# A change to a kernel

A Trainium2 kernel in raw Bass. Each change is traced through the code before it is run; then its result is given, and at the end why.

## The inputs

The reference program's inputs, by name, type and shape:

~~~text
L0_attn_x: float32 [2, 2048, 512]
L0_attn_Wq: float32 [512, 2048]
L0_attn_Wk: float32 [512, 2048]
L0_attn_Wv: float32 [512, 2048]
L0_attn_Wa: float32 [512, 16]
L0_attn_ba: float32 [16]
L0_attn_Wb: float32 [512, 16]
L0_attn_bb: float32 [16]
L0_attn_Wg: float32 [512, 2048]
L0_attn_Wo: float32 [2048, 512]
L0_attn_qcw: float32 [2048, 4]
L0_attn_qcb: float32 [2048]
L0_attn_kcw: float32 [2048, 4]
L0_attn_kcb: float32 [2048]
L0_attn_vcw: float32 [2048, 4]
L0_attn_vcb: float32 [2048]
L0_attn_ln_w: float32 [128]
L0_attn_ln_b: float32 [128]
L0_ffn_topk_idx: int32 [2, 256, 4]
L0_ffn_topk_weight: float32 [2, 256, 4]
L0_ffn_gate_weight: float32 [16, 352, 512]
L0_ffn_up_weight: float32 [16, 352, 512]
L0_ffn_down_weight: float32 [16, 512, 352]
~~~

## The kernel

This version passes the check below. Parts that the changes do not touch are left out, as marked.

~~~python
from contextlib import ExitStack
import concourse.bass as bass
import concourse.mybir as mybir
F32 = mybir.dt.float32
F32R = mybir.dt.float32r
I32 = mybir.dt.int32
ALU = mybir.AluOpType
ACT = mybir.ActivationFunctionType
P = 128
B, T, HID = 2, 2048, 512
H, D = 16, 128
KS = 4
NT = B * T
KC = HID // P
C = 128
G = 4
GT = G * C
GROUPS = T // GT
NG = NT // GT
NH = B * H
E, I, TOPK = 16, 352, 4
IC = [(0, 128), (128, 128), (256, 96)]
S_K = float(D) ** -0.5
EPS = 1e-5
SB = 8
LEVELS = [8, 16]
STEPS = 19
CHAIN = {1: 0, 2: 1, 4: 2, 5: 3, 7: 4, 8: 5, 10: 6, 11: 7, 13: 8, 14: 9, 16: 10, 17: 11}
PIECES = [len(range(-(-48 * i // (2 * STEPS)), -(-48 * (i + 1) // (2 * STEPS)))) for i in range(2 * STEPS)]
A_AT, T8_AT = 0, 4
SOLVE_AT = {17: (0, 2), 18: (2, 4), 0: (4, 6), 1: (6, 7)}
MT_AT = {6: 0, 9: 1}
TT_AT = {7: 0, 10: 1}
Y32_AT, T32_AT, Y64_AT, T64_AT = 13, 14, 16, 17
L_AT, BASE_AT, DECAY_AT = 12, 16, 8
MASK_AT = {14: 0, 15: 1}
STEP_PER = 1 + 2 * len(LEVELS)
LATE_PER = 4
SOLVE_PER = 2 * (SB - 1)
BUILT = 9 + 5 * len(LEVELS)
CONV_AT = {6: (0, 0), 7: (0, 1), 8: (0, 2), 11: (1, 0), 12: (1, 1), 13: (1, 2), 16: (2, 0), 17: (2, 1), 18: (2, 2)}
def wait(eng, sem, value):
    if isinstance(value, int) and value <= 0:
        return
    eng.wait_ge(sem, value)
def fixed(eng, value, most):
    return value if isinstance(value, int) else eng.snap(eng.to_reg(value), max_val=most)
def loop(eng, n, turn):
    turn(0)
    with eng.Fori(1, n) as i:
        turn(i)
def program(nc, x, Wq, Wk, Wv, Wab, bab, Wg, Wo, taps, ln_w, ln_b, topk_idx, topk_weight, gate_up, down, out):
    with ExitStack() as ctx:
        def sb(name, shape, dt=F32):
            return ctx.enter_context(nc.sbuf_tensor(name, shape, dt))
        xT_hi_d = nc.dram_tensor("xT_hi_d", (NG, P, KC, GT), F32, kind="Internal").ap()
        xT_lo_d = nc.dram_tensor("xT_lo_d", (NG, P, KC, GT), F32, kind="Internal").ap()
        alpha_d = nc.dram_tensor("alpha_d", (NG, H, GT), F32, kind="Internal").ap()
        beta_d = nc.dram_tensor("beta_d", (NG, H, GT), F32, kind="Internal").ap()
        oT_d = nc.dram_tensor("oT_d", (NH, P, T), F32, kind="Internal").ap()
# ... lines 61 to 65 left out
        bank = [ctx.enter_context(nc.psum_tensor(f"bank{i}", [P, 512], F32)) for i in range(8)]
# ... lines 67 to 70 left out
def prepare(nc, bank, ident, pow_half, moe, inputs, xT_d, gates_d):
    x_rows, Wab, bab, topk_idx, topk_weight, gate_up, down = inputs
    xT_hi_d, xT_lo_d = xT_d
    DOWN, PREP = (bank[4], bank[5], bank[2], bank[3]), bank[6:8]
    NM = len(IC)
    TT = GT // P
    with ExitStack() as ctx:
        def sb(name, shape, dt=F32):
            return ctx.enter_context(nc.sbuf_tensor(name, shape, dt))
        def sem(name):
            return ctx.enter_context(nc.semaphore(name))
# ... lines 82 to 100 left out
        stats = sb("stats", [P, TT, 6])
        mv = sb("mv", [P, TT, 2])
        veps = sb("veps", [P, TT])
        rstd = sb("rstd", [P, TT])
# ... lines 105 to 114 left out
        stats_done = sem("stats_done")
# ... lines 116 to 145 left out
        def parts(g):
            return (x_hi, x_lo) if isinstance(g, int) and g == 0 else (xT_hi, xT_lo)
# ... lines 148 to 150 left out
            def load_x(g):
                sp.dma_start(x_in[:], x_rows[bass.ds(g * GT, GT), :].rearrange("(i p) n -> p i n", p=P))\
                  .then_inc(x_loaded, 16)
            def load_expert(i):
                e = fixed(sp, i & (E - 1), E - 1)
                wait(sp, gu_lo_done, i)
                sp.dma_start(gu_raw[:], gate_up[bass.ds(e, 1)].rearrange("o (k p) n -> p (o k) n", p=P))\
                  .then_inc(gu_loaded, 16)
                wait(sp, dn_lo_done, i)
                sp.dma_start(dn_raw[:, 0:2], down[bass.ds(e, 1), 0:2 * P].rearrange("o (k p) n -> p (o k) n", p=P))\
                  .then_inc(dn_loaded, 16)
                sp.dma_start(dn_raw[0:I - 2 * P, 2], down[bass.ds(e, 1), 2 * P:I].rearrange("o p n -> (o p) n"))\
                  .then_inc(dn_loaded, 16)
            def store(g):
                hi, lo = parts(g)
                wait(sp, hi_done, g * TT + TT)
                sp.dma_start(xT_hi_d[bass.ds(g, 1)].rearrange("o p k t -> (o p) k t"), hi[:].bitcast(F32))\
                  .then_inc(xT_stored, 16)
                wait(sp, ab_done, g + 1)
                wait(sp, lo_done, g * TT + TT)
                sp.dma_start(xT_lo_d[bass.ds(g, 1)].rearrange("o p k t -> (o p) k t"), lo[:].bitcast(F32))\
                  .then_inc(xT_stored, 16)
                for part, dst in enumerate(gates_d):
                    sp.dma_start(dst[bass.ds(g, 1)].rearrange("o h t -> (o h) t"), ab[part * H:(part + 1) * H, :])\
                      .then_inc(ab_stored, 16)
# ... lines 176 to 204 left out
            def cut_low(e, q):
                wait(pool, dn_hi_done, e + 1)
                pool.tensor_tensor(dn_lo[:, q], dn_raw[:], dn_hi[:, q].bitcast(F32), ALU.subtract)\
                    .then_inc(dn_lo_done, 1)
            def deviation(g):
                wait(pool, veps_done, 2 * g + 2)
                pool.tensor_tensor(rstd[:], veps[:], pow_half[:], ALU.pow).then_inc(rstd_done, 1)
            def low(g, tiles):
                hi, lo = parts(g)
                for i in tiles:
                    cols = slice(i * P, (i + 1) * P)
                    wait(pool, hi_done, g * TT + i + 1)
                    if i == 0:
                        wait(pool, xT_stored, g * 32)
                    pool.tensor_tensor(lo[:, :, cols], xT[:, :, cols], hi[:, :, cols].bitcast(F32),
                                       ALU.subtract).then_inc(lo_done, 1)
# ... lines 221 to 257 left out
            def normalise(g):
                wait(dve, rstd_done, g + 1)
                wait(dve, turned, g * TT)
                for i in range(TT):
                    dve.tensor_scalar(xn[:, i], x_in[:, i], mv[:, i, 0:1], rstd[:, i:i + 1],
                                      ALU.subtract, ALU.mult).then_inc(xn_done, 1)
# ... lines 264 to 278 left out
            def cut_low(e, q):
                wait(dve, gu_hi_done, e + 1)
                dve.tensor_tensor(gu_lo[:, q], gu_raw[:], gu_hi[:, q].bitcast(F32), ALU.subtract)\
                   .then_inc(gu_lo_done, 1)
# ... lines 283 to 307 left out
            def cut_high(e, q):
                wait(act, gu_loaded, 16 * e + 16)
                act.activation(gu_hi[:, q], gu_raw[:], ACT.Copy).then_inc(gu_hi_done, 1)
                wait(act, dn_loaded, 32 * e + 32)
                act.activation(dn_hi[:, q], dn_raw[:], ACT.Copy).then_inc(dn_hi_done, 1)
            def take(g, tiles):
                for i in tiles:
                    if i == 0:
                        wait(act, xT_stored, g * 32)
                        wait(act, lo_done, g * TT)
                        wait(act, z_done, g)
                    cols = slice(i * P, (i + 1) * P)
                    tile = PREP[i % 2][:, :].rearrange("p (k n) -> p k n", k=KC)
                    wait(act, turned, g * TT + i + 1)
                    act.activation(xT[:, :, cols], tile, ACT.Copy)
                    act.activation(parts(g)[0][:, :, cols], tile, ACT.Copy).then_inc(hi_done, 1)
            def gates(g):
                wait(act, z_done, g + 1)
                wait(act, ab_stored, g * 32)
                act.activation(ab[:], PREP[0][0:2 * H, :], ACT.Sigmoid, bias=bab_s[:, 0:1]).then_inc(ab_done, 1)
# ... lines 328 to 351 left out
        def _(pe):
            def turn_tiles(g, tiles):
                for i in tiles:
                    wait(pe, xn_done, g * TT + i + 1)
                    wait(pe, hi_done, g * TT + i - 1)
                    if i == 0:
                        wait(pe, ab_done, g)
                    for k in range(KC):
                        last = pe.transpose(PREP[i % 2][:, k * P:(k + 1) * P], xn[:, i, k * P:(k + 1) * P], ident[:, 0])
                    last.then_inc(turned, 1)
            def gates(g):
                wait(pe, hi_done, g * TT + TT)
                for k in range(KC):
                    last = pe.matmul(PREP[0][0:2 * H, :], wab[:, k], xT[:, k], start=(k == 0), stop=(k == KC - 1))
                last.then_inc(z_done, 1)
# ... lines 367 to 370 left out
            wait(pe, lo_done, TT)
            def turn(j, group=True):
                for q in range(2):
                    e = 2 * j + q
# ... lines 375 to 414 left out
def heads(nc, bank, ident, pow_half, xT_hi_d, xT_lo_d, alpha_d, beta_d, oT_d, weights, taps, ln_w, ln_b):
    NPROJ = len(weights)
    with ExitStack() as ctx:
        def sb(name, shape, dt=F32):
            return ctx.enter_context(nc.sbuf_tensor(name, shape, dt))
        def sem(name):
            return ctx.enter_context(nc.semaphore(name))
# ... lines 422 to 433 left out
        tap = sb("tap", [P, 3, KS + 1])
        conv = [sb(f"conv{i}", [P, GT + KS - 1]) for i in range(3)]
        kq = sb("kq", [P, 2, 2, GT])
        vT = sb("vT", [P, GT])
        gT = sb("gT", [P, GROUPS, GT])
# ... lines 439 to 443 left out
        k_gamma = sb("k_gamma", [P, 2, GT])
        q_gamma = sb("q_gamma", [P, 2, GT])
        LT = sb("LT", [P, 2, G, C])
# ... lines 447 to 452 left out
        AT = sb("AT", [P, 2, G, C])
        masked = sb("masked", [P, len(LEVELS), G, C])
        TT = sb("TT", [P, 2, G, C])
        Tn = sb("Tn", [P, G, C])
        MT = sb("MT", [P, G, C])
        k_rows = sb("k_rows", [P, 2, G, D])
        v_rows = sb("v_rows", [P, 2, G, D])
        S = sb("S", [P, D])
        R = sb("R", [P, D])
        Wc = sb("Wc", [P, D])
        stats = sb("hstats", [P, G, 6])
        mv = sb("hmv", [P, G, 2])
        veps = sb("hveps", [P, G])
        rstd = sb("hrstd", [P, G])
        on = sb("on", [P, G, D])
        oT = sb("oT", [P, GT])
        oG = sb("oG", [P, GT])
        PJ, IB, TR, CH, OB = bank[0:2], bank[2:4], bank[4], bank[5], bank[6:8]
        built = sem("hbuilt")
        ln_loaded = sem("ln_loaded")
        x_loaded = [sem(f"hx_loaded{g}") for g in range(GROUPS)]
        w_loaded = [sem(f"w_loaded{i}") for i in range(NPROJ)]
        tap_loaded = sem("tap_loaded")
        alpha_loaded = [sem(f"alpha_loaded{i}") for i in range(2)]
# ... lines 477 to 483 left out
        chain_done = sem("chain_done")
# ... lines 485 to 489 left out
        tanh_done = sem("tanh_done")
# ... lines 491 to 498 left out
        w_done = sem("w_done")
# ... lines 500 to 504 left out
        decay_done = sem("decay_done")
# ... lines 506 to 511 left out
        at_done = sem("at_done")
# ... lines 513 to 516 left out
        r_done = sem("r_done")
        s_done = sem("s_done")
        conv_done = sem("conv_done")
        stats_done = sem("hstats_done")
        mv_done = sem("hmv_done")
        veps_done = sem("hveps_done")
        on_done = sem("on_done")
        mask_done = sem("mask_done")
        solve_done = sem("solve_done")
        t8_done = sem("t8_done")
        kb_done = sem("kb_done")
        kq_gamma_done = sem("kq_gamma_done")
        rstd_done = sem("hrstd_done")
        oG_done = sem("oG_done")
        block = ctx.enter_context(nc.Block())
        def turns(eng, turn):
            turn(eng, -1, 2, False, False, True, False)
            turn(eng, -1, 3, False, True, True, False)
            for g in range(GROUPS):
                turn(eng, 0, g, True, True, True, g > 0)
            with eng.Fori(1, NH - 1) as hh:
                for g in range(GROUPS):
                    turn(eng, hh, g, True, True, True, True)
            for g in range(GROUPS):
                turn(eng, NH - 1, g, True, g < 3, g < 2, True)
            turn(eng, NH, 0, False, False, False, True)
        def counter(hh, g):
            def at(per, d, c=0):
                return hh * (GROUPS * per) + ((g + d) * per + c)
            return at
        def half(c):
            return slice(2 * c, 2 * c + 2)
        def chunk(c):
            return slice(c * C, (c + 1) * C)
        def has_next(hh):
            return not isinstance(hh, int) or 0 <= hh < NH - 1
        def row_loads(hh, g):
            return (hh * (GROUPS // 2)) * 16 + ((g + 2) // 2 + 1) * 16
        @block.sync
        def _(sp):
            def load_x(b, g):
                group = b * GROUPS + g
                sp.dma_start(x_hi[:, :, g * GT:(g + 1) * GT].bitcast(F32), xT_hi_d[group]).then_inc(x_loaded[g], 16)
                sp.dma_start(x_lo[:, :, g * GT:(g + 1) * GT].bitcast(F32), xT_lo_d[group]).then_inc(x_loaded[g], 16)
            def load_w(i, h):
                sp.dma_start(w_raw[:, i], weights[i][:, bass.ds(h * D, D)].rearrange("(k p) n -> p k n", p=P))\
                  .then_inc(w_loaded[i], 16)
            def load_tap(h):
                sp.dma_start(tap_next[:], taps[bass.ds(h, 1)].rearrange("o p (i j) -> (o p) i j", i=3))\
                  .then_inc(tap_loaded, 16)
            batch = [0]
            def load_rows(dst, src, hh, g, q, sem):
                b = hh // H if isinstance(hh, int) else batch[0]
                rows = src.rearrange("g h t -> (g h) t")[bass.ds(hh + (b * (GROUPS - 1) + g) * H, 1)]
                sp.dma_start(dst[:, q], rows.to_broadcast([P, GT])).then_inc(sem[q], 16)
            def turn(hh, g, x_next=None, after_next=True, last=False):
                at = counter(hh, g)
                later, q = (hh, 3) if g == 0 else (hh + 1, g - 1), (g + 3) % 2
# ... lines 575 to 637 left out
        def _(pool):
# ... lines 639 to 668 left out
            def cut_low(i, value):
                pool.wait_ge(whi_done, value)
                pool.tensor_tensor(w_lo[:, i], w_raw[:, i], w_hi[:, i].bitcast(F32), ALU.subtract).then_inc(wlo_done, 1)
            for i in range(NPROJ):
                cut_low(i, i + 1)
            def turn(pool, hh, g, chain, inv, proj, ln):
                at = counter(hh, g)
                for s in range(STEPS):
# ... lines 677 to 691 left out
                    if inv and s == 1:
                        pool.wait_ge(solve_done, at(SOLVE_PER, 2))
                        wait(pool, chain_done, at(12, 0))
                        pool.tensor_tensor(TT[:, (g + 1) % 2].rearrange("p c (q t) -> p c q t", t=SB),
                                           Tc[:].rearrange("p c (o t) -> p c o t", o=1).to_broadcast([P, G, P // SB, SB]),
                                           same[:].rearrange("p (c q t) -> p c q t", c=1, t=SB)
                                           .to_broadcast([P, G, P // SB, SB]), ALU.mult).then_inc(t8_done, 1)
                    if proj and s in MASK_AT:
                        lvl = MASK_AT[s]
# ... lines 701 to 705 left out
                    if ln and s == 5:
                        pool.wait_ge(veps_done, at(1, 0))
                        pool.tensor_tensor(rstd[:], veps[:], pow_half[:], ALU.pow).then_inc(rstd_done, 1)
                    if inv and s in (6, 7):
                        i, par = s - 6, (g + 1) % 2
                        if i == 0:
                            pool.wait_ge(gamma_done, at(1, 2))
                            wait(pool, chain_done, at(12, 0))
                        dst = (k_gamma, q_gamma)[i][:, par].rearrange("p (c t) -> p c t", c=G)
                        pool.tensor_tensor(dst, kq[:, par, i].rearrange("p (c t) -> p c t", c=G),
                                           gamma[:, par, :, i:i + C], ALU.mult).then_inc(kq_gamma_done, 1)
                    if proj and s == 10:
                        pool.wait_ge(silu_done, at(3, 2, 1))
                        pool.wait_ge(beta_loaded[g % 2], row_loads(hh, g))
                        wait(pool, k_turned, at(1, 2))
                        pool.tensor_tensor(k_beta[:], kq[:, g % 2, 0], beta[:, g % 2], ALU.mult).then_inc(kb_done, 1)
                    if ln and s == 11:
                        pool.wait_ge(oT_done, at(1, 0))
                        wait(pool, o_stored, at(16, -1))
                        pool.wait_ge(gate_done, at(1, 0))
                        pool.tensor_tensor(oG[:], oT[:], gT[:, (g - 1) % 4], ALU.mult).then_inc(oG_done, 1)
                    if proj and (g == 1 and s in (7, 12, 17) or g == 2 and s == 1) and has_next(hh):
                        i = {7: 0, 12: 1, 17: 2, 1: 3}[s]
# ... lines 729 to 731 left out
        def _(dve):
            dve.memset(S[:], 0.0).then_inc(s_done, 1)
            for c in range(G):
                dve.tensor_reduce(sel[:, c], ident[:, 0].rearrange("p (q i) -> p i q", i=SB), mybir.AxisListType.X,
                                  ALU.add).then_inc(sel_built, 1)
            dve.wait_ge(built, BUILT)
            dve.wait_ge(tap_loaded, 16)
            dve.tensor_copy(tap[:], tap_next[:]).then_inc(tap_copied, 1)
            def turn(dve, hh, g, chain, inv, proj, ln):
                at = counter(hh, g)
                par, cur = (g + 1) % 2, g % 2
                for s in range(STEPS):
                    if inv and s == A_AT:
                        for c in range(2):
                            dve.wait_ge(step_done[c], at(STEP_PER, 1, 1))
                            if c == 0:
                                dve.wait_ge(decay_done, at(1, 2))
                            wait(dve, chain_done, at(12, 0))
                            dve.tensor_tensor(AT[:, par, half(c)], IB[c][:, 0:2 * C].rearrange("p (c t) -> p c t", c=2),
                                              decay[:, half(c), 1:1 + C], ALU.mult).then_inc(at_done, 1)
                    if g == 2 and s == 0 and proj and has_next(hh):
                        dve.wait_ge(tap_loaded, (hh + 2) * 16)
                        dve.wait_ge(silu_done, at(3, 2))
                        dve.tensor_copy(tap[:], tap_next[:]).then_inc(tap_copied, 1)
                    if ln and s == 2:
                        dve.wait_ge(chain_done, at(12, 0))
                        wait(dve, on_done, at(4, -1))
                        for c in range(G):
                            dve.bn_stats(stats[:, c], OB[(g - 1) % 2][:, chunk(c)]).then_inc(stats_done, 1)
                    if ln and s == 3:
                        dve.wait_ge(stats_done, at(4, 0))
                    if inv and s == 3:
                        dve.wait_ge(k_turned, at(1, 2))
                        dve.tensor_tensor(k_rows[:, par], TR[:].rearrange("p (c d) -> p c d", c=G),
                                          decay[:, :, C:C + 1].to_broadcast([P, G, D]), ALU.mult).then_inc(k_done, 1)
                    if chain and s in CHAIN:
                        k = CHAIN[s]
                        c, r = k // 3, k % 3
                        if r == 0:
                            dve.wait_ge(chain_done, at(12, 0, k + 1))
                            if c == 0:
                                dve.wait_ge(v_done, at(1, 1))
                            dve.scalar_tensor_tensor(out=R[:], in0=CH[:, 0:D], scalar=-S_K, in1=v_rows[:, cur, c],
                                                     op0=ALU.mult, op1=ALU.add).then_inc(r_done, 1)
                        if r == 2:
                            dve.wait_ge(chain_done, at(12, 0, k + 1))
                            dve.wait_ge(s_done, at(4, 0, c + 1))
                            if g == 3 and c == 3:
                                dve.memset(S[:], 0.0).then_inc(s_done, 1)
                            else:
                                dve.scalar_tensor_tensor(out=S[:], in0=S[:], scalar=gamma[:, cur, c, C:C + 1],
                                                         in1=CH[:, 2 * D:3 * D], op0=ALU.mult, op1=ALU.add)\
                                   .then_inc(s_done, 1)
                    if inv and s == T8_AT:
                        dve.wait_ge(t8_done, at(1, 2))
                        wait(dve, late_done, at(LATE_PER, 0, 3))
                        for c in range(2):
                            dve.transpose(Tn[:, half(c)], TT[:, par, half(c)]).then_inc(tn_done[c], 1)
                    if ln and s == 4:
                        for c in range(G):
                            dve.bn_aggr(mv[:, c], stats[:, c]).then_inc(mv_done, 1)
                        dve.wait_ge(mv_done, at(4, 0))
                        dve.tensor_scalar(veps[:], mv[:, :, 1], EPS, None, ALU.add).then_inc(veps_done, 1)
                    if s == 5 and inv:
                        dve.wait_ge(alpha_loaded[par], row_loads(hh, g - 1))
                        wait(dve, s_done, at(4, 0, 1))
                        wait(dve, kq_gamma_done, at(2, 0))
                        for c in range(G):
                            last = dve.tensor_tensor_scan(gamma[:, par, c, 1:1 + C], alpha[:, par, chunk(c)], zeros[:],
                                                          1.0, ALU.mult, ALU.add)
                        last.then_inc(gamma_done, 1)
                    if ln and s == 7:
                        dve.wait_ge(rstd_done, at(1, 0))
                        wait(dve, o_turned, at(1, -1))
                        for c in range(G):
                            dve.tensor_scalar(on[:, c], OB[(g - 1) % 2][:, chunk(c)], mv[:, c, 0:1], rstd[:, c:c + 1],
                                              ALU.subtract, ALU.mult).then_inc(on_done, 1)
                    if inv and s in TT_AT:
                        lvl = TT_AT[s]
                        for c in range(2):
                            dve.wait_ge(step_done[c], at(STEP_PER, 1, 2 * lvl + 3))
                            dve.tensor_tensor(TT[:, par, half(c)], TT[:, par, half(c)],
# ... lines 814 to 821 left out
                    if proj and s in CONV_AT:
                        i, j = CONV_AT[s]
                        if j == 0:
                            dve.wait_ge(tap_done, at(3, 2, i + 1))
                        else:
                            dve.wait_ge(conv_done, at(9, 2, 3 * i + j))
                        to = slice(KS - 2 - j, KS - 2 - j + GT)
                        dve.scalar_tensor_tensor(out=conv[i][:, to], in0=PJ[i % 2][:], scalar=tap[:, i, j + 1:j + 2],
                                                 in1=conv[i][:, to], op0=ALU.mult, op1=ALU.add).then_inc(conv_done, 1)
                    if proj and s == DECAY_AT:
                        dve.wait_ge(alpha_loaded[cur], row_loads(hh, g))
                        wait(dve, k_done, at(1, 2))
                        wait(dve, at_done, at(2, 2))
                        for c in range(G):
# ... lines 836 to 851 left out
                    if proj and s == L_AT + 2:
                        dve.wait_ge(diag_done, at(1, 3))
                        wait(dve, lx_done, at(1, 2))
                        dve.tensor_reduce(Lc[:], diag[:].rearrange("p c (q t) -> p c t q", t=SB), mybir.AxisListType.X,
                                          ALU.add).then_inc(lc_done, 1)
                    if proj and s == L_AT + 3:
                        dve.wait_ge(lc_done, at(1, 3))
                        wait(dve, spread_done, at(1, 2))
                        dve.tensor_tensor(Lx[:], Lc[:].rearrange("p c (t o) -> p c t o", o=1).to_broadcast([P, G, SB, SB]),
                                          sel[:].rearrange("p c (o i) -> p c o i", o=1).to_broadcast([P, G, SB, SB]),
                                          ALU.mult).then_inc(lx_done, 1)
            turns(dve, turn)
        @block.scalar
        def _(act):
            act.wait_ge(built, BUILT)
            act.wait_ge(ln_loaded, 32)
            def cut_high(i, loads):
                act.wait_ge(w_loaded[i], loads)
                act.activation(w_hi[:, i], w_raw[:, i], ACT.Copy).then_inc(whi_done, 1)
            for i in range(NPROJ):
                cut_high(i, 16)
            def turn(act, hh, g, chain, inv, proj, ln):
                at = counter(hh, g)
                par, cur = (g + 1) % 2, g % 2
                for s in range(STEPS):
                    if s == 0 and inv:
                        act.wait_ge(conv_done, at(9, 2))
                        wait(act, v_turned, at(1, 1))
                        act.activation(vT[:], conv[2][:, 0:GT], ACT.Silu, bias=tap[:, 2, KS:KS + 1]).then_inc(silu_done, 1)
                        act.wait_ge(proj_done, at(NPROJ, 2))
                        wait(act, oG_done, at(1, -2))
                        act.activation(gT[:, (g + 1) % 4], PJ[1][:], ACT.Tanh, scale=0.5).then_inc(tanh_done, 1)
                    if s == 2 and inv:
                        act.wait_ge(tanh_done, at(1, 2))
                        act.activation(gT[:, (g + 1) % 4], gT[:, (g + 1) % 4], ACT.Copy, scale=0.5, bias=0.5)\
                           .then_inc(gate_done, 1)
                    if inv and s in MT_AT:
                        lvl = MT_AT[s]
                        for c in range(2):
                            act.wait_ge(step_done[c], at(STEP_PER, 1, 2 * lvl + 2))
                            act.activation(MT[:, half(c)], IB[c][:, 0:2 * C].rearrange("p (c t) -> p c t", c=2),
                                           ACT.Copy).then_inc(copied[c], 1)
                    if inv and s in (Y32_AT, T32_AT):
                        k = 0 if s == Y32_AT else 1
                        act.wait_ge(late_done, at(LATE_PER, 1, k + 1))
                        for u in range(0, P, 64):
                            lo, hi = slice(u, u + 32), slice(u + 32, u + 64)
                            w = IB[k][:, 0:GT // 2].rearrange("p (c t) -> p c t", c=G)
                            if k == 0:
                                act.activation(MT[hi, :, lo], w[hi, :, 0:32], ACT.Copy).then_inc(mt32_done, 1)
                            else:
                                act.activation(TT[lo, par, :, hi], w[lo, :, 0:32], ACT.Copy, scale=-1.0)\
                                   .then_inc(tt64_done, 1)
                    if inv and s in (Y64_AT, T64_AT):
# ... lines 906 to 908 left out
                        if k == 0:
                            act.activation(MT[64:128, :, 0:64], w[64:128], ACT.Copy).then_inc(mt64_done, 1)
                        else:
                            act.activation(TT[0:64, par, :, 64:128], w[0:64], ACT.Copy, scale=-1.0)\
                               .then_inc(tt128_done, 1)
                    if chain and s in CHAIN and CHAIN[s] % 3 == 1:
                        k = CHAIN[s]
                        act.wait_ge(chain_done, at(12, 0, k + 1))
                        act.activation(Wc[:], CH[:, D:2 * D], ACT.Copy, scale=S_K).then_inc(w_done, 1)
                    if proj and s == BASE_AT:
                        act.wait_ge(spread_done, at(1, 3))
                        wait(act, t8_done, at(1, 2))
                        act.activation(Lb[:].rearrange("p c t i -> p (c t i)"), TR[:, 0:G * SB * SB], ACT.Copy)\
                           .then_inc(lb_done, 1)
                    if proj and s in (5, 10, 15):
# ... lines 924 to 926 left out
                        if i == 0:
                            act.wait_ge(tap_copied, (hh + 1) + (1 if g >= 2 else 0))
                        wait(act, silu_done, at(3, 1, i + 1))
                        wait(act, conv_done, at(9, 1, 3 * i + 3))
                        late = zeros[:, 0:KS - 1] if ahead == 0 else conv[i][:, GT:GT + KS - 1]
                        act.activation(conv[i][:, 0:KS - 1], late, ACT.Copy).then_inc(carried, 1)
                        act.wait_ge(carried, at(3, 2, i + 1))
                        act.activation(conv[i][:, KS - 1:], PJ[i % 2][:], ACT.Copy, scale=tap[:, i, 0:1])\
                           .then_inc(tap_done, 1)
                    if inv and s == 6:
                        act.wait_ge(v_turned, at(1, 2))
                        wait(act, r_done, at(4, -1, 4))
                        act.activation(v_rows[:, par], TR[:].rearrange("p (c d) -> p c d", c=G), ACT.Copy)\
                           .then_inc(v_done, 1)
                    if proj and s in (9, 14):
                        i = (9, 14).index(s)
                        act.wait_ge(conv_done, at(9, 2, 3 * i + 3))
                        wait(act, kq_gamma_done, at(2, 1))
                        act.activation(kq[:, cur, i], conv[i][:, 0:GT], ACT.Silu, bias=tap[:, i, KS:KS + 1]).then_inc(silu_done, 1)
                    if ln and s == 10:
                        act.wait_ge(o_turned, at(1, 0))
# ... lines 948 to 956 left out
        def _(pe):
            def turn(pe, hh, g, chain, inv, proj, ln):
# ... lines 959 to 961 left out
                def project_some(n):
                    cols = slice((g + 2) % 4 * GT, (g + 2) % 4 * GT + GT)
                    for _ in range(n):
                        i, j = divmod(sent[0], 3 * KC)
                        k, part = divmod(j, 3)
                        sent[0] += 1
                        dst = PJ[i % 2][:]
                        if j == 0:
                            if i == 0:
                                wait(pe, conv_done, at(9, 2))
                                pe.wait_ge(x_loaded[(g + 2) % 4], (((hh + (1 if g >= 2 else 0)) >> 4) + 1) * 32)
                            if i == 1:
                                wait(pe, tanh_done, at(1, 2))
                            if i >= 2:
                                pe.wait_ge(conv_done, at(9, 2, 3 * i - 3))
                            pe.wait_ge(wlo_done, (hh + (1 if g >= 2 else 0)) * NPROJ + (i + 1))
                        a, b = ((w_hi, x_hi), (w_hi, x_lo), (w_lo, x_hi))[part]
                        last = pe.matmul(dst, a[:, i, k], b[:, k, cols], start=(j == 0), stop=(j == 3 * KC - 1))
                        if j == 3 * KC - 1:
                            last.then_inc(proj_done, 1)
                def step(c, s):
# ... lines 983 to 1009 left out
                def late_waits(s):
                    if s == Y32_AT:
                        for c in range(2):
                            pe.wait_ge(tn_done[c], at(len(LEVELS) + 1, 2))
                    if s == T32_AT:
                        pe.wait_ge(mt32_done, at(2, 2))
                    if s == Y64_AT:
                        pe.wait_ge(tt64_done, at(2, 2))
                        pe.wait_ge(tn64_done, at(1, 2))
                    if s == T64_AT:
                        pe.wait_ge(mt64_done, at(1, 2))
                def late(s):
                    b = 32 if s in (Y32_AT, T32_AT) else 64
                    first = s in (Y32_AT, Y64_AT)
                    for c in range(G):
                        for u in range(0, P, 2 * b):
                            lo, hi = slice(u, u + b), slice(u + b, u + 2 * b)
                            cols = slice(c * 64, c * 64 + b)
                            if first:
                                last = pe.matmul(IB[0][hi, cols], LT[lo, par, c, hi], Tn[lo, c, lo], start=True, stop=True)
                            else:
                                last = pe.matmul(IB[1][lo, cols], MT[hi, c, lo], TT[hi, par, c, hi], start=True, stop=True)
                    last.then_inc(late_done, 1)
                def chain_step(k):
                    c, r = divmod(k, 3)
                    o = OB[cur][:, chunk(c)]
                    if r == 0:
                        pe.wait_ge(s_done, at(4, 0, c + 1))
                        if c == 0:
                            pe.wait_ge(kq_gamma_done, at(2, 1))
                            wait(pe, on_done, at(4, -1))
                        pe.matmul(o, q_gamma[:, cur, chunk(c)], S[:], start=True, stop=False)
                        pe.matmul(CH[:, 0:D], k_gamma[:, cur, chunk(c)], S[:], start=True, stop=True)\
                          .then_inc(chain_done, 1)
                    if r == 1:
                        pe.wait_ge(r_done, at(4, 0, c + 1))
                        if c == 0:
                            pe.wait_ge(tt128_done, at(1, 1))
                        pe.matmul(CH[:, D:2 * D], TT[:, cur, c], R[:], start=True, stop=True).then_inc(chain_done, 1)
                    if r == 2:
                        pe.wait_ge(w_done, at(4, 0, c + 1))
                        if c == 0:
                            pe.wait_ge(k_done, at(1, 1))
                            pe.wait_ge(at_done, at(2, 1))
                        pe.matmul(o, AT[:, cur, c], Wc[:], start=False, stop=True)
                        pe.matmul(CH[:, 2 * D:3 * D], k_rows[:, cur, c], Wc[:], start=True, stop=True)\
                          .then_inc(chain_done, 1)
                for s in range(STEPS):
                    if inv:
                        step(0, s)
                    by_blocks = inv and s in (Y32_AT, T32_AT, Y64_AT, T64_AT)
                    if by_blocks:
# ... lines 1062 to 1085 left out
                    if ln and s == 9:
                        pe.wait_ge(on_done, at(4, 0))
                        if inv:
                            pe.wait_ge(v_done, at(1, 2))
# ... lines 1090 to 1102 left out
                    if proj and s == BASE_AT:
                        pe.wait_ge(lx_done, at(1, 3))
                        pe.matmul(TR[:, 0:G * SB * SB], same[:], Lx[:].rearrange("p c t i -> p (c t i)"),
                                  start=True, stop=True).then_inc(spread_done, 1)
            turns(pe, turn)
def project(nc, bank, moe, x_rows, oT_d, Wo, out_rows):
    HQ = 4
    with ExitStack() as ctx:
        def sb(name, shape, dt=F32):
            return ctx.enter_context(nc.sbuf_tensor(name, shape, dt))
        def sem(name):
            return ctx.enter_context(nc.semaphore(name))
# ... lines 1115 to 1134 left out
        PAIRS = NT // P // 2
        MOE_PAIRS = GT // P // 2
        block = ctx.enter_context(nc.Block())
        @block.sync
        def _(sp):
            def load_o(b, i, q):
                sp.dma_start(o_raw[:, q], oT[bass.ds(b, 1), :, :, bass.ds(i * (2 * P) + q * P, P)]
                             .rearrange("o p h t -> (o p) h t")).then_inc(o_loaded[q], 16)
            load_o(0, 0, 0)
            wo_rows = Wo.rearrange("(h p) n -> p h n", p=P)
            for k in range(H // HQ):
                sp.dma_start(wo_raw[:, k * HQ:(k + 1) * HQ], wo_rows[:, k * HQ:(k + 1) * HQ]).then_inc(wo_loaded[k], 16)
            def turn(b, i, begun=False):
                j = b * (PAIRS // B) + i
                for q in range(2):
                    if not (begun and q == 0):
                        wait(sp, o_lo_done, 2 * j + q - 1)
                        load_o(b, i, q)
                    wait(sp, y_done, 2 * j + q - 1)
                    sp.dma_start(x_t[:, q], x_rows[bass.ds(j * (2 * P) + q * P, P), :]).then_inc(x_loaded[q], 16)
# ... lines 1155 to 1160 left out
        def _(pool):
            def turn(j):
                for q in range(2):
                    wait(pool, y_done, 2 * j + q + 1)
                    pool.dma_start(out_rows[bass.ds(j * (2 * P) + q * P, P), :], y[:, q]).then_inc(y_stored[q], 16)
            loop(pool, PAIRS, turn)
            for q in range(2):
                wait(pool, y_stored[q], 16 * PAIRS)
# ... lines 1169 to 1175 left out
            def turn(j, skip=0):
                for q in range(skip, 2):
                    wait(act, o_loaded[q], 16 * j + 16)
                    wait(act, tile_done, 2 * j + q - 1)
                    act.activation(o_hi[:, q], o_raw[:, q], ACT.Copy).then_inc(o_hi_done, 1)
# ... lines 1181 to 1185 left out
            def cut(j, q):
                wait(dve, o_hi_done, 2 * j + q + 1)
                wait(dve, tile_done, 2 * j + q - 1)
                dve.tensor_tensor(o_lo[:, q], o_raw[:, q], o_hi[:, q].bitcast(F32), ALU.subtract)\
                   .then_inc(o_lo_done, 1)
            def finish(j, q):
                wait(dve, x_loaded[q], 16 * j + 16)
                if isinstance(j, int) and j < MOE_PAIRS:
                    dve.tensor_tensor(x_t[:, q], x_t[:, q], moe[:, 2 * j + q], ALU.add).then_inc(x_moe_done, 1)
                    wait(dve, x_moe_done, 2 * j + q + 1)
                wait(dve, tile_done, 2 * j + q + 1)
                wait(dve, y_stored[q], 16 * j)
                dve.tensor_tensor(y[:, q], bank[q][:], x_t[:, q], ALU.add).then_inc(y_done, 1)
            def turn(j, last=False):
                cut(j, 1)
                finish(j, 0)
                if not last:
                    cut(j + 1, 0)
                finish(j, 1)
# ... lines 1205 to 1216 left out
            def turn(j):
                for q in range(2):
                    wait(pe, o_hi_done, 2 * j + q + 1)
                    wait(pe, o_lo_done, 2 * j + q + 1)
                    wait(pe, y_done, 2 * j + q - 1)
                    for i in range(H):
                        if isinstance(j, int) and j == 0 and q == 0 and i % HQ == 0:
                            pe.wait_ge(wo_lo_done, i // HQ + 1)
                        pe.matmul(bank[q][:], o_hi[:, q, i], wo_hi[:, i], start=(i == 0), stop=False)
                        pe.matmul(bank[q][:], o_hi[:, q, i], wo_lo[:, i], start=False, stop=False)
                        last = pe.matmul(bank[q][:], o_lo[:, q, i], wo_hi[:, i], start=False, stop=(i == H - 1))
                    last.then_inc(tile_done, 1)
            loop(pe, PAIRS, turn)
def kernel(**inputs):
# ... lines 1231 to 1250 left out
    for name, v in laid.items():
        v = np.ascontiguousarray(v)
        arrays[f"in_{name}"] = v
        args[name] = nc.dram_tensor(f"in_{name}", v.shape, _mybir.dt.from_np(v.dtype), kind="ExternalInput").ap()
    args["out"] = nc.dram_tensor("out_0", laid["x"].shape, F32, kind="ExternalOutput").ap()
# ... lines 1256 to 1259 left out
~~~

## The check

Each version is built for the chip and then run in the instruction-level simulator with its race detector on. The run must end, and the outputs must be finite and agree with the reference within bounds. A version can fail by a data race, a semaphore race, a deadlock, NaN or inf, wrong values, a read of memory that it has not written, or a refusal by the build. The simulator fills memory that was never written with NaN and refuses most reads of bytes that still belong to an earlier tile. The race detector takes semaphore waits and drains, with what follows from them, as order. Queue order serves between TensorE's matmuls and transposes, except in the row-tile case below; on another engine it does not order a compute instruction's write after an earlier compute instruction's read, whatever the distance. It also counts as data races, when nothing orders them, two engines on one PSUM bank and 32-partition quadrant, reads included; two matmuls from different row tiles of one tiling mode into one bank and quadrant; and two Pool instructions in which different Q7 cores both read or both write the same 16 partitions, the cores being counted from each operand's start partition. A wait on an engine's compute instruction covers its earlier compute instructions. Most reads of SBUF or PSUM bytes last written under another tensor's name are refused, padding included.

## Change 1, to the kernel above

~~~diff
--- before.py
+++ after.py
@@ -467,7 +467,9 @@
         on = sb("on", [P, G, D])
         oT = sb("oT", [P, GT])
         oG = sb("oG", [P, GT])
-        PJ, IB, TR, CH, OB = bank[0:2], bank[2:4], bank[4], bank[5], bank[6:8]
+        PJ = (bank[0], bank[1], bank[2], bank[1])
+        IB = (bank[3][:, 0:2 * C], bank[3][:, 2 * C:4 * C])
+        TR, CH, OB = bank[4], bank[5], bank[6:8]
         built = sem("hbuilt")
         ln_loaded = sem("ln_loaded")
         x_loaded = [sem(f"hx_loaded{g}") for g in range(GROUPS)]
@@ -826,7 +828,7 @@
                         else:
                             dve.wait_ge(conv_done, at(9, 2, 3 * i + j))
                         to = slice(KS - 2 - j, KS - 2 - j + GT)
-                        dve.scalar_tensor_tensor(out=conv[i][:, to], in0=PJ[i % 2][:], scalar=tap[:, i, j + 1:j + 2],
+                        dve.scalar_tensor_tensor(out=conv[i][:, to], in0=PJ[i][:], scalar=tap[:, i, j + 1:j + 2],
                                                  in1=conv[i][:, to], op0=ALU.mult, op1=ALU.add).then_inc(conv_done, 1)
                     if proj and s == DECAY_AT:
                         dve.wait_ge(alpha_loaded[cur], row_loads(hh, g))
@@ -880,7 +882,7 @@
                         act.activation(vT[:], conv[2][:, 0:GT], ACT.Silu, bias=tap[:, 2, KS:KS + 1]).then_inc(silu_done, 1)
                         act.wait_ge(proj_done, at(NPROJ, 2))
                         wait(act, oG_done, at(1, -2))
-                        act.activation(gT[:, (g + 1) % 4], PJ[1][:], ACT.Tanh, scale=0.5).then_inc(tanh_done, 1)
+                        act.activation(gT[:, (g + 1) % 4], PJ[3][:], ACT.Tanh, scale=0.5).then_inc(tanh_done, 1)
                     if s == 2 and inv:
                         act.wait_ge(tanh_done, at(1, 2))
                         act.activation(gT[:, (g + 1) % 4], gT[:, (g + 1) % 4], ACT.Copy, scale=0.5, bias=0.5)\
@@ -931,7 +933,7 @@
                         late = zeros[:, 0:KS - 1] if ahead == 0 else conv[i][:, GT:GT + KS - 1]
                         act.activation(conv[i][:, 0:KS - 1], late, ACT.Copy).then_inc(carried, 1)
                         act.wait_ge(carried, at(3, 2, i + 1))
-                        act.activation(conv[i][:, KS - 1:], PJ[i % 2][:], ACT.Copy, scale=tap[:, i, 0:1])\
+                        act.activation(conv[i][:, KS - 1:], PJ[i][:], ACT.Copy, scale=tap[:, i, 0:1])\
                            .then_inc(tap_done, 1)
                     if inv and s == 6:
                         act.wait_ge(v_turned, at(1, 2))
@@ -965,15 +967,17 @@
                         i, j = divmod(sent[0], 3 * KC)
                         k, part = divmod(j, 3)
                         sent[0] += 1
-                        dst = PJ[i % 2][:]
+                        dst = PJ[i][:]
                         if j == 0:
                             if i == 0:
-                                wait(pe, conv_done, at(9, 2))
+                                wait(pe, conv_done, at(9, 1, 3))
                                 pe.wait_ge(x_loaded[(g + 2) % 4], (((hh + (1 if g >= 2 else 0)) >> 4) + 1) * 32)
                             if i == 1:
                                 wait(pe, tanh_done, at(1, 2))
-                            if i >= 2:
-                                pe.wait_ge(conv_done, at(9, 2, 3 * i - 3))
+                            if i == 2:
+                                wait(pe, conv_done, at(9, 2))
+                            if i == 3:
+                                pe.wait_ge(conv_done, at(9, 2, 6))
                             pe.wait_ge(wlo_done, (hh + (1 if g >= 2 else 0)) * NPROJ + (i + 1))
                         a, b = ((w_hi, x_hi), (w_hi, x_lo), (w_lo, x_hi))[part]
                         last = pe.matmul(dst, a[:, i, k], b[:, k, cols], start=(j == 0), stop=(j == 3 * KC - 1))
~~~

### Trace

**Step 1. The hunks.**
- Bank tuple: `PJ` becomes banks 0, 1, 2, 1. `IB` becomes two 256-column views of `bank[3]`, replacing whole banks 2 and 3. `TR`, `CH`, `OB` keep banks 4, 5, 6-7.
- DVE convolution: `in0` is `PJ[i]` for i = 0..2, so banks 0, 1, 2 (was 0, 1, 0).
- ACT tanh: source is `PJ[3]`, still bank 1.
- ACT tap copy: source is `PJ[i]`, which moves i = 2 to bank 2.
- PE projection: `dst = PJ[i]`. The i = 0 wait becomes `at(9, 1, 3)`, i = 2 waits `at(9, 2)`, i = 3 waits `at(9, 2, 6)`.

**Step 2. Shapes and operands.** Each `IB` view is 2*C = 256 fp32 columns, 1 KiB; two fill the 2 KiB bank. The printed users take `IB[c][:, 0:2 * C]` and `IB[k][:, 0:GT // 2]`, both 256 columns. In `late`, `cols = slice(c * 64, c * 64 + b)` ends at most at 3*64+64 = 256. Nothing printed runs past its half. PE writes while DVE and ACT read, all legal PSUM engines. No new tensor name appears, so the first-write question reduces to the same matmuls at new addresses.

**Step 3. Is the weaker i = 0 wait enough?** Bank 0 now belongs to i = 0 alone. Its readers are the tap copy and the three convolutions with i = 0. `CONV_AT` runs (0,0), (0,1), (0,2) at s = 6, 7, 8, then i = 1, then i = 2.
- Turn hh = -1, g = 2: `at(9,1,3)` = -36 + 27 + 3 = -6, skipped; nothing has used the bank.
- hh = -1, g = 3: -36 + 36 + 3 = 3, the three i = 0 convolutions of the previous turn.
- hh = 0, g = 0: 9 + 3 = 12, nine from the earlier turn plus three.
- hh = 14, g = 3: 504 + 36 + 3 = 543, again three into the previous turn's nine.

The first convolution waits `tap_done`, so ACT's read is covered through it. This weaker count suffices for bank 0.

**Step 4. Banks 1 and 2 in the projection.** For i = 1, the last reader of bank 1 is the preceding tanh, and `wait(pe, tanh_done, at(1, 2))` names it: at hh = -1, g = 3 the count is -4 + 5 = 1, the first tanh, issued at that turn's s = 0. For i = 2, the last reader of bank 2 is the preceding i = 2 convolution, and `at(9, 2)` counts all nine: at hh = -1, g = 3 this is -36 + 45 = 9. At g = 2 it is 0 and there is no reader. For i = 3, bank 1 was read by the current i = 1 convolutions; `at(9, 2, 6)` is six into the current nine, which includes i = 1's last. The old i >= 2 form gave the same 6 at i = 3. Bank 0, 1 and 2 reuse is ordered, and none of these waits asks for a later event, so no cycle is introduced.

**Step 5. Does a projection write still meet an `IB` access?** `IB` no longer touches bank 2 and `PJ` never touches bank 3. Those two streams are apart. Bank 2's use as `DOWN` in `prepare` is an earlier phase and keeps the same tensor name.

**Step 6. Do the late block steps stay ordered inside the single bank?** Y32 writes `IB[0]`; ACT reads it and increments `mt32_done` twice. T32 waits `mt32_done` at `at(2, 2)` before writing `IB[1]`. ACT then reads `IB[1]` and increments `tt64_done`; Y64 waits that at `at(2, 2)`. T64 waits `mt64_done`. Each write into the other half therefore follows the read. Row tiles within one pass: for b = 32, u = 0 and u = 64 write different quadrants (32-63 and 96-127 in Y32, 0-31 and 64-95 in T32), so they do not share a bank and quadrant. For b = 64 there is one u. These phases hold.

**Step 7. What about the per-half steps?** Here `c` = 0 and 1 are separate streams with `step_done[0]` and `step_done[1]`. PE issues `step(0, s)` each s; `step`'s body and the call for c = 1 are partly left out. The readers are printed:

`dve.wait_ge(step_done[c], at(STEP_PER, 1, 1))` then a read of `IB[c][:, 0:2 * C]` into `AT[:, par, half(c)]`;

`act.wait_ge(step_done[c], at(STEP_PER, 1, 2 * lvl + 2))` then the copy of `IB[c]` into `MT`, with `copied[c]`.

TT at s = 7 and 10 similarly waits on `step_done[c]` per half.

At hh = -1, g = 3, `STEP_PER` = 5: the A^T read waits `step_done[0]` >= -20 + 20 + 1 = 1. DVE may begin reading bank 3 columns 0-255 as soon as half 0's product is finished. Half 1's product fills columns 256-511 of that same bank, all quadrants, and its completion is a separate semaphore that DVE awaits only for its second read. Is half 1's write ordered against DVE's read of half 0? DVE's first read waits only for `step_done[0]`, `decay_done` and `chain_done`; none counts half 1's matmuls. The opposite order would require PE to wait for half 0's `at_done` before starting half 1.

**Step 8. Could a chained wait supply that order?** Take MT at s = 6. ACT reads half 0 after `step_done[0]` reaches 2. Half 1's matmul for the same level needs its own operands, and whatever releases `IB[1]` from the A^T read. The A^T read of `IB[1]` is DVE's second, so waiting on its `at_done` does cover DVE's read of `IB[0]` of the A^T stage, but not ACT's later read of `IB[0]` at the MT stage. Similarly `copied[1]` covers ACT's earlier copy for c = 0, but the DVE TT read of `IB[0]` comes after and is only ordered by half 0's semaphores. The split `step_done[c]`, `copied[c]`, `tn_done[c]` is there to let one half's evacuation overlap the other half's product. That was sound when the halves were banks 2 and 3. A middle trip, hh = 7, g = 1, has the same relation with larger counts: MT level 0 waits 7*20 + 2*5 + 2 = 152 on `step_done[0]` only.

**Step 9. Does disjointness of columns excuse it?** The Trainium skill's PSUM page states that a TensorE write and a VectorE or ScalarE access to one bank and quadrant collide even at disjoint columns. The check counts that as a data race, by order and not by timing.

**Step 10. Weighing.** The `PJ` rotation closes on its counts. The halves of `IB` in one bank do not: printed readers are gated per half, and no printed wait orders a half-0 read against a half-1 product. The unseen body of `step` could in principle hold a joint wait, but the unchanged waits were sized for two banks. Values would likely remain right in order, and no deadlock cycle shows. The forecast is a PSUM bank conflict between PE on one half of bank 3 and DVE or ACT on the other, met in the first inverse turn.

Verdict before the run: it fails with a data race (chance of passing: 8 in 100).

### Result

The version failed with a data race.

~~~text
PsumBankConflict: PSUM bank conflict (core 0): DVE READ(bank3) and the earlier PE WRITE(bank3) both use PSUM bank 3, partitions 0-31, and nothing orders them: the earlier instruction is PE instruction #1947 and engine DVE is only synchronized with PE instructions through #1943.
Prior Instruction I-5444 :  PE Matmult out=[dt.float32@bank3_set+384:[[512, 128], [1, 128]]] in=[dt.float32@kq_set+896:[[2048, 128], [1, 128]], dt.float32@k_beta_set+384:[[512, 128], [1, 128]]] start_tensor_calc=True stop_tensor_calc=True tile_size=(128, 128) tile_position=(0, 0)  update:S[step_done_b]++1
Current Instruction I-2731 : DVE TensorTensor wait:S[decay_done]>=1 out=[dt.float32@AT_set:[[1024, 128], [1, 256]]] in=[dt.float32@bank3_set:[[512, 128], [1, 256]], dt.float32@decay_set+1:[[516, 128], [129, 2], [1, 128]]] op=AluOpType.mult  update:S[at_done]++1
~~~

## Trying a fix

Steps 7 and 8 found it: DVE's half-0 read into `AT` is synchronised through PE #1943, while #1947 writes `bank3_set+384`, half 1, and increments `step_done_b`. A repair must make readers await both halves and PE await both halves' reads, at the A, `MT` and `TT` stages alike.

~~~diff
--- before.py
+++ after.py
@@ -747,4 +747,5 @@
                         for c in range(2):
                             dve.wait_ge(step_done[c], at(STEP_PER, 1, 1))
+                        for c in range(2):
                             if c == 0:
                                 dve.wait_ge(decay_done, at(1, 2))
@@ -813,4 +814,5 @@
                         for c in range(2):
                             dve.wait_ge(step_done[c], at(STEP_PER, 1, 2 * lvl + 3))
+                        for c in range(2):
                             dve.tensor_tensor(TT[:, par, half(c)], TT[:, par, half(c)],
                                               IB[c][:, 0:2 * C].rearrange("p (c t) -> p c t", c=2), ALU.subtract)\
@@ -892,4 +894,5 @@
                         for c in range(2):
                             act.wait_ge(step_done[c], at(STEP_PER, 1, 2 * lvl + 2))
+                        for c in range(2):
                             act.activation(MT[:, half(c)], IB[c][:, 0:2 * C].rearrange("p (c t) -> p c t", c=2),
                                            ACT.Copy).then_inc(copied[c], 1)
@@ -1061,4 +1064,10 @@
                 for s in range(STEPS):
                     if inv:
+                        if s == A_AT:
+                            wait(pe, tt128_done, at(1, 1))
+                        if s in MT_AT:
+                            pe.wait_ge(tn_done[1], at(len(LEVELS) + 1, 1, MT_AT[s] + 1))
+                        if s in TT_AT:
+                            pe.wait_ge(copied[1], at(len(LEVELS), 1, TT_AT[s] + 1))
                         step(0, s)
                     by_blocks = inv and s in (Y32_AT, T32_AT, Y64_AT, T64_AT)
~~~

Both products now precede either read. Before the next products, `tn_done[1]` covers both DVE reads, `copied[1]` both ACT copies, and `tt128_done` the last late read. In the first inverse turn their first counts are 1, 1 and 0. The risk is the left-out body of `step`: products likely go out at the same `s` as their readers. An earlier issue would leave a race, and a half-1 product delayed past the next wait would deadlock. Chance of passing: 77 in 100.

The patched version passed the check.

The run confirms that the added waits leave no race for the check; the patched version was not run on a chip. They cure the fault and keep one bank, but give up overlapping one half's product with the other half's read. That `step` issues each product at its reader's `s` was a guess. No wait was tested alone. "A repair must make readers await both halves" is too strong: separate banks, as before, also serve.

## Why change 1 failed

The rule comes from the check: two engines on one bank and 32-partition quadrant need an order. Before the change the halves lay in banks 2 and 3, so waits kept per half sufficed.

A chip would be harmed whenever the accesses overlap: the Trainium skill's PSUM page reports `PSUM_COLLISION` and wrong reads for a TensorE write beside a VectorE read, disjoint columns included. That overlap on a chip is not run.

The trace in hindsight. Step 7 decided it and holds: it named the `AT` read of half 0 against half 1's product in bank 3. Its count of 1 and step 8's 140 + 10 + 2 = 152 recount correctly, as do step 3's -6, 3, 12 and 543. Step 7's view of how half 1 is issued, and step 8's account of what releases half 1's matmuls, rested on the left-out body of `step`. The first result settles step 10's doubt about "a joint wait" for this read: none orders the pair. The `MT` and `TT` reads were not reached in the failing run. The patched version passed with waits at all three stages, so it does not show which of those later reads raced.

To carry over. When two buffers that had a PSUM bank each are packed into one bank, check that any two accesses by different engines in one 32-partition quadrant of that bank are ordered, one to each half included, and two reads included. Semaphores kept per half do not by themselves give that order, and disjoint columns do not remove the conflict.
